# PSUM bank rotation for the attention scores in the last group: five banks in place of three

A Trainium2 kernel in raw Bass, reviewed for correctness before it was run.

## The reference

~~~python
import numpy as np
import jax
import jax.numpy as jnp
def _softmax(x, axis=-1):
    return jax.nn.softmax(x, axis=axis)
def _gelu(x):
    return jax.nn.gelu(x, approximate=True)
def _silu(x):
    return jax.nn.silu(x)
def _sigmoid(x):
    return jax.nn.sigmoid(x)
def _layernorm(x, axis=-1, eps=1e-05):
    m = jnp.mean(x, axis=axis, keepdims=True)
    v = jnp.var(x, axis=axis, keepdims=True)
    return (x - m) / jnp.sqrt(v + eps)
def _scatter_add(tgt, idx, src, axis=0):
    return tgt.at[idx].add(src)
def _segment_sum(src, seg, n):
    return jax.ops.segment_sum(src, seg, n)
kernel_name = 'mk_macaron_d1_jaxref_r8_8198d4'
def setup_inputs(seed: int=0):
    np.random.seed(seed)
    _w = jnp.asarray
    def _L0_attn_setup():
        import jax, jax.numpy as jnp
        import numpy as np
        EMBED_DIM = 256
        NUM_HEADS = 32
        NUM_KV_HEADS = 8
        HEAD_DIM = EMBED_DIM // NUM_HEADS
        KV_REPEAT = NUM_HEADS // NUM_KV_HEADS
        ROPE_BASE = 10000.0
        def rotate_half(x):
            x_even = x[..., ::2]
            x_odd = x[..., 1::2]
            return jnp.stack((-x_odd, x_even), axis=-1).reshape(x.shape)
        def rope_cos_sin(seq_len, dtype, start_pos=0):
            inv_freq = 1.0 / ROPE_BASE ** (jnp.arange(0, HEAD_DIM, 2, dtype=jnp.float32) / HEAD_DIM)
            pos = jnp.arange(start_pos, start_pos + seq_len, dtype=jnp.float32)
            freqs = jnp.outer(pos, inv_freq)
            cos = jnp.repeat(jnp.cos(freqs), 2, axis=-1).astype(dtype)
            sin = jnp.repeat(jnp.sin(freqs), 2, axis=-1).astype(dtype)
            return (cos[None, None], sin[None, None])
        key = jax.random.key(seed)
        ks = jax.random.split(key, 5)
        s = 0.02
        x = jax.random.normal(ks[0], (2, 256, EMBED_DIM), dtype=jnp.float32)
        Wq = jax.random.normal(ks[1], (EMBED_DIM, EMBED_DIM), dtype=jnp.float32) * s
        Wk = jax.random.normal(ks[2], (EMBED_DIM, NUM_KV_HEADS * HEAD_DIM), dtype=jnp.float32) * s
        Wv = jax.random.normal(ks[3], (EMBED_DIM, NUM_KV_HEADS * HEAD_DIM), dtype=jnp.float32) * s
        Wo = jax.random.normal(ks[4], (EMBED_DIM, EMBED_DIM), dtype=jnp.float32) * s
        return {'x': x, 'Wq': Wq, 'bq': jnp.zeros((EMBED_DIM,), jnp.float32), 'Wk': Wk, 'bk': jnp.zeros((NUM_KV_HEADS * HEAD_DIM,), jnp.float32), 'Wv': Wv, 'bv': jnp.zeros((NUM_KV_HEADS * HEAD_DIM,), jnp.float32), 'Wo': Wo, 'bo': jnp.zeros((EMBED_DIM,), jnp.float32)}
    _L0_attn_in = _L0_attn_setup()
    def _L0_ffn_setup():
        import jax, jax.numpy as jnp
        import numpy as np
        def _sparsify_2to4(h):
            B, S, I = h.shape
            g = h.reshape(B, S, I // 4, 4)
            a = jnp.abs(g)
            _, idx = jax.lax.top_k(a, 2)
            pos = jnp.arange(4)
            mask = (pos == idx[..., 0:1]) | (pos == idx[..., 1:2])
            return (g * mask.astype(g.dtype)).reshape(B, S, I)
        key = jax.random.key(seed)
        k1, k2, k3, k4 = jax.random.split(key, 4)
        B, S, H, I = (4, 256, 256, 1024)
        x = jax.random.normal(k1, (B, S, H), dtype=jnp.float32)
        w_gate = jax.random.normal(k2, (H, I), dtype=jnp.float32) / np.sqrt(H)
        w_up = jax.random.normal(k3, (H, I), dtype=jnp.float32) / np.sqrt(H)
        w_down = jax.random.normal(k4, (I, H), dtype=jnp.float32) / np.sqrt(I)
        return {'x': x, 'w_gate': w_gate, 'w_up': w_up, 'w_down': w_down}
    _L0_ffn_in = _L0_ffn_setup()
    _d = {'L0_attn_x': _L0_attn_in['x'], 'L0_attn_Wq': _L0_attn_in['Wq'], 'L0_attn_bq': _L0_attn_in['bq'], 'L0_attn_Wk': _L0_attn_in['Wk'], 'L0_attn_bk': _L0_attn_in['bk'], 'L0_attn_Wv': _L0_attn_in['Wv'], 'L0_attn_bv': _L0_attn_in['bv'], 'L0_attn_Wo': _L0_attn_in['Wo'], 'L0_attn_bo': _L0_attn_in['bo'], 'L0_ffn_w_gate': _L0_ffn_in['w_gate'], 'L0_ffn_w_up': _L0_ffn_in['w_up'], 'L0_ffn_w_down': _L0_ffn_in['w_down']}
    _x0 = _d['L0_attn_x']
    _d['L0_attn_x'] = jax.random.normal(jax.random.fold_in(jax.random.key(seed), 1), (2, 1024, 256), dtype=_x0.dtype)
    del _x0
    return _d
def reference(L0_attn_x, L0_attn_Wq, L0_attn_bq, L0_attn_Wk, L0_attn_bk, L0_attn_Wv, L0_attn_bv, L0_attn_Wo, L0_attn_bo, L0_ffn_w_gate, L0_ffn_w_up, L0_ffn_w_down):
    def _L0_attn_ref(x, Wq, bq, Wk, bk, Wv, bv, Wo, bo):
        import jax, jax.numpy as jnp
        import numpy as np
        EMBED_DIM = 256
        NUM_HEADS = 32
        NUM_KV_HEADS = 8
        HEAD_DIM = EMBED_DIM // NUM_HEADS
        KV_REPEAT = NUM_HEADS // NUM_KV_HEADS
        ROPE_BASE = 10000.0
        def rotate_half(x):
            x_even = x[..., ::2]
            x_odd = x[..., 1::2]
            return jnp.stack((-x_odd, x_even), axis=-1).reshape(x.shape)
        def rope_cos_sin(seq_len, dtype, start_pos=0):
            inv_freq = 1.0 / ROPE_BASE ** (jnp.arange(0, HEAD_DIM, 2, dtype=jnp.float32) / HEAD_DIM)
            pos = jnp.arange(start_pos, start_pos + seq_len, dtype=jnp.float32)
            freqs = jnp.outer(pos, inv_freq)
            cos = jnp.repeat(jnp.cos(freqs), 2, axis=-1).astype(dtype)
            sin = jnp.repeat(jnp.sin(freqs), 2, axis=-1).astype(dtype)
            return (cos[None, None], sin[None, None])
        B, T, C = x.shape
        q = (x @ Wq + bq).reshape(B, T, NUM_HEADS, HEAD_DIM).transpose(0, 2, 1, 3)
        k = (x @ Wk + bk).reshape(B, T, NUM_KV_HEADS, HEAD_DIM).transpose(0, 2, 1, 3)
        v = (x @ Wv + bv).reshape(B, T, NUM_KV_HEADS, HEAD_DIM).transpose(0, 2, 1, 3)
        cos, sin = rope_cos_sin(T, q.dtype, start_pos=0)
        q = q * cos + rotate_half(q) * sin
        k = k * cos + rotate_half(k) * sin
        k_rep = jnp.repeat(k, KV_REPEAT, axis=1)
        v_rep = jnp.repeat(v, KV_REPEAT, axis=1)
        scale = np.sqrt(HEAD_DIM).astype(np.float32)
        scores = jnp.einsum('bhqd,bhkd->bhqk', q, k_rep) / scale
        qpos = jnp.arange(T)[:, None]
        kpos = jnp.arange(T)[None, :]
        scores = jnp.where((kpos > qpos)[None, None], -jnp.inf, scores)
        attn = jax.nn.softmax(scores, axis=-1)
        out = jnp.einsum('bhqk,bhkd->bhqd', attn, v_rep)
        out = out.transpose(0, 2, 1, 3).reshape(B, T, C)
        return out @ Wo + bo
    def _L0_ffn_ref(x, w_gate, w_up, w_down):
        import jax, jax.numpy as jnp
        import numpy as np
        def _sparsify_2to4(h):
            B, S, I = h.shape
            g = h.reshape(B, S, I // 4, 4)
            a = jnp.abs(g)
            _, idx = jax.lax.top_k(a, 2)
            pos = jnp.arange(4)
            mask = (pos == idx[..., 0:1]) | (pos == idx[..., 1:2])
            return (g * mask.astype(g.dtype)).reshape(B, S, I)
        h = jax.nn.silu(jnp.einsum('bsh,hi->bsi', x, w_gate)) * jnp.einsum('bsh,hi->bsi', x, w_up)
        h_sparse = _sparsify_2to4(h)
        return jnp.einsum('bsi,ih->bsh', h_sparse, w_down)
    x = L0_attn_x
    x = x + 0.5 * _L0_ffn_ref(_layernorm(x, axis=-1), L0_ffn_w_gate, L0_ffn_w_up, L0_ffn_w_down)
    x = x + _L0_attn_ref(_layernorm(x, axis=-1), L0_attn_Wq, L0_attn_bq, L0_attn_Wk, L0_attn_bk, L0_attn_Wv, L0_attn_bv, L0_attn_Wo, L0_attn_bo)
    x = x + 0.5 * _L0_ffn_ref(_layernorm(x, axis=-1), L0_ffn_w_gate, L0_ffn_w_up, L0_ffn_w_down)
    return x
_drawn_inputs = setup_inputs
def setup_inputs(seed=0):
    import zlib
    import numpy as np
    out = dict(_drawn_inputs(seed))
    spreads = {'L0_attn_bq': (0.0, 0.8),
     'L0_attn_bk': (0.0, 0.8),
     'L0_attn_bv': (0.0, 0.285),
     'L0_attn_bo': (0.0, 0.1)}
    factors = {'L0_attn_Wq': 8.0, 'L0_attn_Wk': 8.0, 'L0_attn_Wv': 5.52}
    for name, (base, spread) in spreads.items():
        noise = np.random.default_rng([zlib.crc32(name.encode()), seed]).standard_normal(out[name].shape)
        drawn = base * np.exp(spread * noise) if base else spread * noise
        out[name] = jnp.asarray(drawn.astype(out[name].dtype))
    for name, factor in factors.items():
        out[name] = (out[name] * factor).astype(out[name].dtype)
    return out
~~~

## The kernel before

This version passed the check below.

Parts that the change does not touch are left out, as marked.

~~~python
import concourse.bass as bass
from concourse import mybir
from collections import namedtuple
from contextlib import ExitStack
F32 = mybir.dt.float32
F32R = mybir.dt.float32r
BF16 = mybir.dt.bfloat16
ALU = mybir.AluOpType
ACT = mybir.ActivationFunctionType
P = 128
EPS = 1e-5
ROPE_BASE = 10000.0
MASKED = -1.0e30
LOWEST = -3.0e38
def wait_apart(engine, sem, value, passed):
    engine.wait_ge(sem, value)
    engine.sem_inc(passed, 1)
def make_identity(pool, ident, signal):
    pool.memset(ident[:], 0.0).then_inc(signal, 1)
    pool.wait_ge(signal, 1)
    pool.affine_select(out=ident[:], in_=ident[:], compare_op=ALU.not_equal, fill=1.0, base=0,
                       pattern=[[-1, P]], channel_multiplier=1).then_inc(signal, 1)
# ... lines 23 to 64 left out
def banks(nc, groups):
    with ExitStack() as listed:
        return [[listed.enter_context(nc.psum_tensor(name, shape, F32)) for name, shape in group] for group in groups]
class NormedChunks:
    def __init__(self, nc, ctx, tag, x, ident, N, keep_all=False, region=None, xt_ps=None):
# ... lines 70 to 74 left out
        TPC, C, KT = self.TPC, self.C, self.KT
        def sb(name, shape, dt):
            if region is not None:
                return region.take(f"{tag}_{name}", shape, dt)
            return ctx.enter_context(nc.sbuf_tensor(f"{tag}_{name}", shape, dt))
        def sem(name):
            return ctx.enter_context(nc.semaphore(f"{tag}_{name}"))
# ... lines 82 to 90 left out
        self.xt_ps = xt_ps if xt_ps is not None else ctx.enter_context(nc.psum_tensor(f"{tag}_xt_ps", [P, KT, N], F32))
# ... lines 92 to 158 left out
class WeightLoads:
    def __init__(self, nc, ctx, tag, loads):
        self.loads = loads
        self.loaded = [ctx.enter_context(nc.semaphore(f"{tag}_loaded{n}")) for n in range(len(loads))]
        self.hi_ready = ctx.enter_context(nc.semaphore(f"{tag}_w_hi_ready"))
        self.ready = ctx.enter_context(nc.semaphore(f"{tag}_w_ready"))
# ... lines 165 to 178 left out
def ffn_programs(nc, ctx, tag, x, weights, tiles, first_loads=None, out_rows=None, joined=None, follower=None):
    _, TILES, C = x.shape
    KT = C // P
    wg, wu, wd = weights
    BLKS = wd[0].shape[1]
    J = 4
    N = 512
    TPC = N // P
    CHUNKS = TILES // TPC
    SPARSIFY_STEPS = 10
    HALVES = 2
    TPH = TPC // HALVES
    LAST = (CHUNKS * BLKS - 1) * J
# ... lines 192 to 194 left out
    def sem(name):
        return ctx.enter_context(nc.semaphore(f"{tag}_{name}"))
# ... lines 197 to 228 left out
    def tensor(pe):
        def gate_up(c, blk, j, first):
# ... lines 231 to 242 left out
            else:
                for w, ps in zip((wg, wu), gu[i]):
                    for k in range(KT):
                        last = normed.products(pe, c, k, [[part[:, k, blk, j, :] for part in w]], [ps[:]],
                                               first_use=(blk == 0 and j == 0 and w is wg))
                    last.then_inc(gate_done if w is wg else up_done, 1)
        def down_tile(blk, j, t):
            rows = slice(t * P, (t + 1) * P)
# ... lines 251 to 270 left out
        def last_down():
            for half in range(HALVES):
                for j in range(J):
                    pe.wait_ge(hi_ready, LAST + half * J + j + 1)
                    pe.wait_ge(lo_ready, LAST + half * J + j + 1)
                    for t in range(half * TPH, (half + 1) * TPH):
                        down_tile(BLKS - 1, j, t)
# ... lines 278 to 315 left out
    def scalar(act):
# ... lines 317 to 321 left out
        def last_high_part(half, j):
            act.wait_ge(hs_ready, LAST + half * J + j + 1)
            cols = slice(half * TPH * P, (half + 1) * TPH * P)
            act.activation(hs_hi[:, BLKS - 1, j, cols], hs[:, j, cols], ACT.Copy).then_inc(hi_ready, 1)
# ... lines 326 to 360 left out
        if follower:
            act.wait_ge(w_loads.ready, len(w_loads.loads))
            follower.high_weights(act)
        for c in range(1, CHUNKS - 1):
# ... lines 365 to 372 left out
    def vector(dve):
# ... lines 374 to 408 left out
        def low_part(blk, j):
            dve.wait_ge(hi_ready, LAST - J + j + 1)
            dve.tensor_tensor(hs_lo[:, blk, j, :], hs[:, j, :], hs_hi[:, blk, j, :].bitcast(F32), ALU.subtract).then_inc(lo_ready, 1)
        def last_keep(half, j):
# ... lines 413 to 417 left out
        def last_low_part(half, j):
            dve.wait_ge(hi_ready, LAST + half * J + j + 1)
            cols = slice(half * TPH * P, (half + 1) * TPH * P)
            dve.tensor_tensor(hs_lo[:, BLKS - 1, j, cols], hs[:, j, cols], hs_hi[:, BLKS - 1, j, cols].bitcast(F32),
# ... lines 422 to 497 left out
    def gpsimd(pool):
# ... lines 499 to 506 left out
        if first_loads:
            make_identity(pool, normed.ident, x_loads.ident_ready)
            pool.wait_ge(x_loads.ident_ready, 2)
            pool.tensor_copy(x_loads.ident_bf[:], normed.ident[:]).then_inc(x_loads.ident_ready, 1)
        if not joined:
            normed.inverse_deviation(pool, 0)
# ... lines 513 to 520 left out
    def sync(sp):
# ... lines 522 to 535 left out
        if follower:
            sp.wait_ge(w_loads.ready, len(w_loads.loads))
    return Programs(tensor, scalar, vector, gpsimd, sync)
def qkv_programs(nc, ctx, x, normed, FIRST, w_raw, raw_loaded, bias_cols, bv_row, cos_t, sin_t, q_rows, k_rows, v, group_rows, region, qk_ps, hooks):
    N = 512
    B_T = x.shape[1] * P
    CHUNKS = B_T // N
    QM = 2
    UNITS = QM + 1
    _, KVH, _, HD = v.shape
    KV = KVH * HD
    def sb(name, shape, dt):
        return region.take(f"qkv_{name}", shape, dt)
    def sem(name):
        return ctx.enter_context(nc.semaphore(f"qkv_{name}"))
    TPC, KT = normed.TPC, normed.KT
# ... lines 552 to 554 left out
    T = group_rows.T
# ... lines 556 to 577 left out
    PARTS = 2
# ... lines 579 to 707 left out
    def sync(sp):
# ... lines 709 to 722 left out
        FIRST_BATCH = T // N
        for c in range(FIRST_BATCH):
            store(c)
        group_rows.wait_stored(sp, FIRST_BATCH)
        sp.wait_ge(group_rows.filled, 2)
        group_rows.load_m(sp, 0)
        for c in range(FIRST_BATCH, CHUNKS):
            store(c)
            if c == FIRST_BATCH:
                group_rows.copy_s(sp, 0)
                sp.wait_ge(group_rows.filled, 4)
                group_rows.load_m(sp, 1)
    def banks_free(pe, bank):
# ... lines 736 to 741 left out
class GroupRows:
    LOADS = 2
    LANE = 64
    def __init__(self, nc, ctx, region, q_rows, k_rows, T, HD):
        HEADS, KVH = q_rows.shape[0] // HD, k_rows.shape[0] // HD
# ... lines 747 to 756 left out
        self.filled = ctx.enter_context(nc.semaphore("rows_filled"))
        self.s_loaded = [ctx.enter_context(nc.semaphore(f"s_loaded{e}")) for e in range(2)]
        self.m_loaded = [ctx.enter_context(nc.semaphore(f"m_loaded{e}")) for e in range(2)]
        self.stored = [[ctx.enter_context(nc.semaphore(f"rows_stored{u}_{part}")) for part in range(2)] for u in range(3)]
# ... lines 761 to 780 left out
class Output:
    def __init__(self, nc, ctx, late, hole, x, wo_rows, inverse_rows, KVH, QPK, HD, T, N, y_banks):
        self.x, self.wo_rows, self.KVH, self.QPK, self.HD, self.T, self.N = x, wo_rows, KVH, QPK, HD, T, N
        _, TILES, C = x.shape
# ... lines 785 to 788 left out
        KT = self.KT
        assert QPK * 32 == P and KT == 2 and TILES * P == 2 * T
        tokens = TILES * P
        def sem(name):
            return ctx.enter_context(nc.semaphore(f"out_{name}"))
# ... lines 794 to 855 left out
    def store_inverse(self, sp, b):
        sp.wait_ge(self.inverted, self.PIECES * (b + 1))
        first = self.QC * self.HEADS
        rows = slice(0, first) if b == 0 else slice(first, first + self.QC * self.PER_K)
        count = rows.stop - rows.start
        sp.dma_start(self.inverse_rows[rows], self.den_rows[rows][:, None, :].to_broadcast([count, self.HD, self.N]))\
# ... lines 862 to 869 left out
    def split(self, pool, n):
        b, k, qc = self.EARLY[n]
        chunks = len([c for c in self.EARLY if c[0] == b])
        pool.wait_ge(self.spread_done[b], 16 * chunks)
        cols = self.columns(b, qc)
# ... lines 875 to 901 left out
    def project(self, pe, pair):
        b, qc = divmod(pair // 2, self.QC)
        if pair == 0:
            pe.wait_ge(self.wo_lo_ready, 1)
        pe.wait_ge(self.lo_ready, len(self.EARLY) if b else self.KT * (qc + 1))
        if b == 1:
            pe.wait_ge(self.last_lo_ready, qc + 1)
        if pair >= 2:
            pe.wait_ge(self.y_added, pair - 1)
        for half in range(2):
            rows = slice((2 * pair + half) * P, (2 * pair + half + 1) * P)
            n = 0
            for k in range(self.KT):
                for at, wo in ((self.at_hi, self.wo[0]), (self.at_hi, self.wo[1]), (self.at_lo, self.wo[0])):
                    last = pe.matmul(self.y_ps[pair % 2][:, half, :], at[:, k, rows], wo[:, k, :],
                                     start=(half == 0 and n == 0), stop=(n == 3 * self.KT - 1), skip_group_check=True)
                    n += 1
        last.then_inc(self.y_done, 1)
    def add(self, dve, pair, x_biased):
        dve.wait_ge(x_biased, 2 * pair + 2)
        dve.wait_ge(self.y_done, pair + 1)
        rows = self.x[:, 2 * pair:2 * pair + 2, :].rearrange("p t c -> p (t c)")
        dve.tensor_tensor(rows, self.y_ps[pair % 2][:].rearrange("p t c -> p (t c)"), rows, ALU.add).then_inc(self.y_added, 1)
def attention_programs(nc, ctx, group_rows, v, region, s_ps, m_ps, o_ps, output, normed, ident_bf, x, bo_row, T, HD, earlier):
    q, k, m_loaded = group_rows.q, group_rows.k, group_rows.m_loaded
    s_lane, m_lane = group_rows.s_lane, group_rows.m_lane
    ROWS = group_rows.ROWS
    SHIFT = 2
    KVH = v.shape[1]
    B = x.shape[1] * P // T
    GROUPS = B * KVH
    QPK = group_rows.QPK
    KB = T // P
    N = 512
    QC = T // N
    TPC = N // P
    SCALE = 1.0 / float(HD) ** 0.5
    assert QPK == 4 and QC == 2 and GROUPS % 2 == 0 and ROWS + SHIFT <= group_rows.LANE
    S_UNITS = []
    for qc in range(QC):
        full = [(kb, 0, N, 0) for kb in range(TPC * qc)]
        ends = [(TPC * qc + i, i * P, N - i * P, i * P) for i in range(TPC)]
        joined = (ends[3][0], ends[3][1], P, 0)
        S_UNITS += [(qc, [piece]) for piece in full + ends[:1]] + [(qc, [ends[2]]), (qc, [ends[1], joined])]
    SU = len(S_UNITS)
    SPAN = [slice(min(at for *_, at in pieces), N) for _, pieces in S_UNITS]
    MASKS = [[at for kb, _, _, at in pieces if kb >= TPC * qc] for qc, pieces in S_UNITS]
    DIAGONAL = [u for u in range(SU) if MASKS[u]]
    CHUNK_FIRST = [[q for q, _ in S_UNITS].index(qc) for qc in range(QC)]
    CHUNK_LAST = [first - 1 for first in CHUNK_FIRST[1:]] + [SU - 1]
    M_UNITS = [(t, h, kc, min(N, (t + 1) * P - kc * N)) for t in range(KB) for kc in range(t // TPC + 1)
               for h in range(QPK)]
    MU = len(M_UNITS)
    MU_HALF = TPC * QPK
    def fills(half):
# ... lines 957 to 960 left out
        shared = [three_one[0], twos[0], *three_one[1:3], twos[1], three_one[3]]
        narrow, count = len(shared), len(whole) + len(shared)
        for i in range(count):
            turn = i * narrow // count != (i + 1) * narrow // count
            yield (shared if turn else whole).pop(0)
    M_FILLS = [*fills(M_UNITS[:MU_HALF]), *fills(M_UNITS[MU_HALF:])]
    M_UNITS = [unit for fill in M_FILLS for unit in fill]
    FILL_AT = [i for i, fill in enumerate(M_FILLS) for _ in fill]
    FILL_FIRST = [FILL_AT.index(i) for i in range(len(M_FILLS))]
    FILL_LAST = [first + len(fill) - 1 for first, fill in zip(FILL_FIRST, M_FILLS)]
    COLUMNS = [slice(0, unit[3]) if unit is fill[0] else slice(N - unit[3], N) for fill in M_FILLS for unit in fill]
    assert len(M_UNITS) == MU and all(sum(unit[3] for unit in fill) == N for fill in M_FILLS)
    AHEAD = 2
    M_BANKS = 4
    S_BANKS = 3
    LAST = GROUPS - 1
    ORDER = ("smmmssvsmsmmsmvsmstmmsmssmvmsssmm"
             "mmsmvmsmsmsmvsmsmsmvsmsmmsvsmssms"
             "msmmmsmmsvssmmmsmvssmmmmtssmsmvsmm")
    FIRST_MAXIMA = 16
    FIRST_TURNS = (26, 11)
    LEAD_IN = 1
    FIRST_HEADS = (AHEAD + LEAD_IN) * QPK
    assert [ORDER.count(kind) for kind in "smtv"] == [SU * QPK, MU, QC, SU]
    def steps(g):
        count = dict.fromkeys("smtv", 0)
        for kind in ORDER:
# ... lines 988 to 995 left out
            elif kind == "t":
                n += (g + 1) * QC
                taken = n >= GROUPS * QC
            else:
                n += g * SU
                taken = n < LEAD_IN
            if not taken:
                yield kind, n
    first_steps = [*(("m", n) for n in range(FIRST_TURNS[0])), ("t", 0), *(("m", n) for n in range(FIRST_TURNS[0], MU + FIRST_TURNS[1])),
                   ("t", 1), *(("m", n) for n in range(MU + FIRST_TURNS[1], MU + FIRST_MAXIMA))]
    RING = [step for step in first_steps + [step for g in range(GROUPS) for step in steps(g) if step[0] in "mt"]
            if step[0] == "t" or step[1] % MU in FILL_FIRST]
    RING_BANK = {step: i % M_BANKS for i, step in enumerate(RING)}
    BANK_USER = dict(zip(RING[M_BANKS:], RING))
    def turn_bank(n):
        return RING_BANK["t", n]
    def unit_bank(n):
        return RING_BANK["m", n - n % MU + FILL_FIRST[FILL_AT[n % MU]]]
    def sb(name, shape, dt):
        return region.take(f"att_{name}", shape, dt)
    def sem(name):
        return ctx.enter_context(nc.semaphore(f"att_{name}"))
    vs = [sb(f"vs{e}", [P, KB, 32], F32) for e in range(2)]
    probs = [sb(f"probs{i}", [P, QPK, N], F32) for i in range(5)]
    causal = sb("causal", [P, N], F32)
    scratch = [sb(f"scratch{i}", [P, N], BF16) for i in range(M_BANKS)]
# ... lines 1022 to 1026 left out
    sums = [sb(f"sums{qc}", [P, N], F32) for qc in range(QC)]
    bo = sb("bo", [P, x.shape[2]], F32)
    t_ps = [ps[:QPK * SHIFT, :N // 2].bitcast(BF16) for ps in m_ps]
    masks_ready = sem("masks_ready")
    ones_ready = sem("ones_ready")
    s_loaded = group_rows.s_loaded
    shift_loaded = [sem(f"shift_loaded{i}") for i in range(QC)]
    bo_loaded = sem("bo_loaded")
    v_staged = sem("v_staged")
    m_done = sem("m_done")
    m_taken = sem("m_taken")
    top_ready = sem("top_ready")
    high_ready = sem("high_ready")
    shift_ready = sem("shift_ready")
    t_done = sem("t_done")
    shift_t_ready = sem("shift_t_ready")
    s_done = sem("s_done")
    exp_done = sem("exp_done")
    masked = sem("masked")
    pv_done = sem("pv_done")
    o_taken = sem("o_taken")
    passed = sem("passed")
    x_biased = sem("x_biased")
    banks_free, v_ready = earlier
    WEIGHTS_AT = 2
    FIRST_SCORES = M_BANKS
    assert FIRST_SCORES in FILL_FIRST
    S_FROM = 38
    STAGE_AT = LEAD_IN
    assert FIRST_HEADS <= (MU - S_FROM + 1) // 2 + FIRST_TURNS[1]
    PAIR_AFTER = {1: 0, 2: 1, 5: 2, 6: 3}
    TURN_AFTER = 7
    INVERT = {GROUPS // 2 + 2: 0, GROUPS // 2 + 6: 1}
    INVERT_AT = (6, 12, 18, 24)
    SPLIT = {GROUPS // 2 + 3: (0, 1), GROUPS // 2 + 4: (2, 3), GROUPS // 2 + 6: (4, 5)}
    def wait_bank(pe, step):
        if step in BANK_USER:
            kind, n = BANK_USER[step]
            if kind == "m":
                pe.wait_ge(m_taken, n - n % MU + FILL_LAST[FILL_AT[n % MU]] + 1)
            else:
                pe.wait_ge(shift_t_ready, n + 1)
    def maximum_scores(pe, n):
        g, m = divmod(n, MU)
        t, h, kc, cols = M_UNITS[m]
        if m == 0:
            pe.wait_ge(m_loaded[g % 2], 16 * 2 * (g // 2 + 1))
        wait_bank(pe, ("m", n))
        pe.matmul(m_ps[unit_bank(n)][:, COLUMNS[m]], q[g % 2][m_lane, h, t * P:(t + 1) * P],
                      k[g % 2][m_lane, kc * N:kc * N + cols],
                  start=True, stop=True).then_inc(m_done, 1)
    def turn_shift(pe, n):
        pe.wait_ge(shift_ready, n + 1)
        wait_bank(pe, ("t", n))
        for t in range(TPC):
            last = pe.transpose(t_ps[turn_bank(n)][:, t * P:(t + 1) * P],
                                shift[n % QC][:, t, :, :].rearrange("p h s -> p (h s)"), ident_bf[:])
        last.then_inc(t_done, 1)
    def first_scores(pe):
        banks_free(pe, "m")
        for n in range(FIRST_SCORES):
            maximum_scores(pe, n)
    def tensor(pe):
        def s_head(n):
            g, u, h = n // (SU * QPK), n // QPK % SU, n % QPK
            qc, pieces = S_UNITS[u]
            if h == 0 and u == 0:
                pe.wait_ge(s_loaded[g % 2], 16 * 2 * (g // 2 + 1))
            if h == 0 and u in CHUNK_FIRST:
                pe.wait_ge(shift_loaded[qc], 16 * QPK * (g + 2 if g == LAST else g + 1))
            if n >= S_BANKS:
                pe.wait_ge(exp_done, n - S_BANKS + 1)
            lane = m_lane if g == LAST and h % 2 else s_lane
            for kb, q0, w, at in pieces:
                last = pe.matmul(s_ps[n % S_BANKS][:, at:at + w], k[g % 2][lane, kb * P:(kb + 1) * P],
                                 q[g % 2][lane, h, qc * N + q0:qc * N + q0 + w], start=True, stop=True)
            last.then_inc(s_done, 1)
        def value_unit(g, u):
            qc, pieces = S_UNITS[u]
            n = g * SU + u
            if u == 0:
                pe.wait_ge(v_staged, g + 1)
            if u in CHUNK_FIRST:
                pe.wait_ge(o_taken, QC * g + qc)
            pe.wait_ge(exp_done, QPK * (n + 1))
            if u in DIAGONAL:
                pe.wait_ge(masked, g * sum(map(len, MASKS)) + sum(map(len, MASKS[:u + 1])))
            for kb, q0, w, at in pieces:
                for h in range(QPK):
                    last = pe.matmul(o_ps[32 * h:32 * (h + 1), q0:q0 + w], vs[g % 2][:, kb, :],
                                     probs[u % len(probs)][:, h, at:at + w],
                                     start=(u in CHUNK_FIRST), stop=(u in CHUNK_LAST), skip_group_check=True)
            last.then_inc(pv_done, 1)
        def group(g):
            for kind, n in steps(g):
                if kind == "s":
                    s_head(n)
                elif kind == "m":
                    maximum_scores(pe, n)
                elif kind == "t":
                    turn_shift(pe, n)
                else:
                    u = n % SU
                    value_unit(g, u)
                    if g == LAST and u in PAIR_AFTER:
                        if PAIR_AFTER[u] == 0:
                            pe.wait_ge(m_taken, GROUPS * MU)
                            pe.wait_ge(shift_t_ready, GROUPS * QC)
                        output.project(pe, PAIR_AFTER[u])
                    if g == LAST and u == TURN_AFTER:
                        normed.transpose(pe, 0)
        pe.sem_inc(pv_done, len(probs))
        heads = 0
        for kind, n in first_steps[FIRST_SCORES:]:
# ... lines 1141 to 1143 left out
            maximum_scores(pe, n)
            if n >= MU or (n >= S_FROM and (n - S_FROM) % 2 == 0):
                if heads == 0:
                    banks_free(pe, "s")
# ... lines 1148 to 1150 left out
        for u in range(LEAD_IN):
            value_unit(0, u)
        for g in range(GROUPS):
            group(g)
    def m_unit(dve, g, m):
        t, h, kc, n = M_UNITS[m]
        bank, at = unit_bank(g * MU + m), COLUMNS[m]
        top_of = maxima[:, h, t, kc:kc + 1]
        if m in FILL_FIRST:
            wait_apart(dve, m_done, g * MU + FILL_LAST[FILL_AT[m]] + 1, passed)
        if kc == t // TPC:
            dve.tensor_tensor_reduce(out=scratch[bank][:, at], in0=m_ps[bank][:, at], in1=causal[:, N - n:], scale=1.0,
                                     scalar=LOWEST, op0=ALU.add, op1=ALU.max, accum_out=top_of).then_inc(m_taken, 1)
        else:
            dve.tensor_reduce(top_of, m_ps[bank][:, at], mybir.AxisListType.X, ALU.max).then_inc(m_taken, 1)
    def first_maxima(dve):
        dve.memset(maxima[:], LOWEST).then_inc(passed, 1)
# ... lines 1168 to 1171 left out
    def vector(dve):
        def join_maxima(g):
            dve.wait_ge(m_taken, (g + 1) * MU)
            dve.wait_ge(shift_ready, QC * g)
            dve.tensor_reduce(top[:], maxima[:, :, TPC:, :].rearrange("p h t k -> p t h k"), mybir.AxisListType.X, ALU.max)\
                .then_inc(top_ready, 1)
        def group(g):
            for m in range(MU):
                if g and m == 0:
                    dve.wait_ge(shift_ready, QC * (g - 1) + 1)
# ... lines 1182 to 1185 left out
            join_maxima(g)
        for g in range(GROUPS):
            group(g)
        output.add(dve, 0, x_biased)
        output.add(dve, 1, x_biased)
        tiles_ready(dve, 0)
        normed.statistics(dve, 0)
        normed.normalise(dve, 0)
        for piece in range(output.PIECES):
            output.last_invert(dve, 0, piece)
        output.add(dve, 2, x_biased)
        output.last_split(dve, 0)
        output.add(dve, 3, x_biased)
        normed.both_parts(dve, 0)
    def scalar(act):
        def exponentials(n):
            u, h = n // QPK % SU, n % QPK
            if h == 0:
                act.wait_ge(pv_done, n // QPK + 1)
            act.wait_ge(s_done, n + 1)
            act.activation(probs[u % len(probs)][:, h, SPAN[u]], s_ps[n % S_BANKS][:, SPAN[u]], ACT.Exp,
                           scale=SCALE).then_inc(exp_done, 1)
        def take_shift(n):
            act.wait_ge(t_done, n + 1)
            act.wait_ge(shift_loaded[n % QC], 16 * QPK * (n // QC))
            act.activation(shift_t[n % QC], t_ps[turn_bank(n)], ACT.Copy).then_inc(shift_t_ready, 1)
        def take_sums(g, qc):
            act.wait_ge(pv_done, g * SU + CHUNK_LAST[qc] + 1 + len(probs))
            if g:
                output.wait_stored(act, g - 1, qc)
            act.activation(sums[qc][:], o_ps[:], ACT.Copy).then_inc(o_taken, 1)
        take_shift(0)
        for n in range(FIRST_HEADS):
            exponentials(n)
        take_shift(1)
        ended = []
        for g in range(GROUPS):
            for kind, n in steps(g):
                if kind == "s":
                    exponentials(n)
                    if ended:
                        take_sums(*ended.pop())
                elif kind == "t":
                    take_shift(n)
                elif kind == "v" and n % SU in CHUNK_LAST:
                    ended.append((g, CHUNK_LAST.index(n % SU)))
        take_sums(*ended.pop())
        act.wait_ge(o_taken, QC * GROUPS)
        output.store(act, sums, LAST, QC - 1, numerators=False)
    def gpsimd(pool):
        def mask(g, u):
            wait_apart(pool, exp_done, QPK * (g * SU + u + 1), passed)
            for at in MASKS[u]:
                blk = probs[u % len(probs)][:, :, at:at + P]
                pool.affine_select(out=blk, in_=blk, compare_op=ALU.is_ge, fill=0.0, base=0,
                                   pattern=[[0, QPK], [1, P]], channel_multiplier=-1).then_inc(masked, 1)
# ... lines 1242 to 1246 left out
        def add_bias(g):
            tile = x[:, g:g + 1, :].rearrange("p a c -> p (a c)")
            pool.tensor_tensor(tile, tile, bo[:], ALU.add).then_inc(x_biased, 1)
        def split_maxima(g, qc):
            if qc:
                pool.wait_ge(top_ready, g + 1)
                whole = top[:]
            else:
                pool.wait_ge(m_taken, g * MU + MU_HALF)
                whole = maxima[:, :, :TPC, 0].rearrange("p h t -> p t h")
            pool.tensor_copy(shift[qc][:, :, :, 0], whole).then_inc(high_ready, 1)
# ... lines 1258 to 1260 left out
        def mask_behind(n):
            g, u = n // (SU * QPK), n // QPK % SU
            if n % QPK == QPK - 1 and u in DIAGONAL:
                mask(g, u)
                if u == CHUNK_LAST[0]:
# ... lines 1266 to 1268 left out
                    for chunk in SPLIT.get(g, ()):
                        output.split(pool, chunk)
                    if g == LAST:
                        normed.inverse_deviation(pool, 0)
        def group(g):
            for kind, n in steps(g):
# ... lines 1275 to 1280 left out
                elif kind == "v" and n % SU == STAGE_AT and g < LAST:
                    pool.wait_ge(pv_done, g * SU + len(probs))
                    stage_values(g + 1)
        for e in range(2):
# ... lines 1285 to 1303 left out
    def sync(sp):
        LOADS = group_rows.LOADS
        load_m = group_rows.load_m
        def load_shift(g, qc):
            sp.wait_ge(shift_t_ready, QC * g + qc + 1)
            for lane in (s_lane, m_lane) if g == LAST else (s_lane,):
                rows = slice(lane.start + ROWS, lane.start + ROWS + SHIFT)
# ... lines 1311 to 1316 left out
        def next_m(g):
            sp.wait_ge(s_loaded[g % 2], 16 * LOADS * (g // 2 + 1))
            sp.wait_ge(m_done, MU * (g + 1))
            if g + 2 == KVH:
                group_rows.wait_stored(sp, GROUPS // KVH * QC)
            load_m(sp, g + 2)
        def group(g):
            if g < LAST:
                sp.wait_ge(s_done, QPK * SU * g)
                group_rows.copy_s(sp, g + 1)
                load_shift(g + 1, 0)
# ... lines 1328 to 1338 left out
            store_sums(g, 1)
        sp.dma_start(bo[:], bo_row.partition_broadcast(P)).then_inc(bo_loaded, 16)
        load_shift(0, 0)
        load_shift(0, 1)
# ... lines 1343 to 1345 left out
    def take_bank(pe):
        pe.wait_ge(o_taken, GROUPS * QC)
    def y_free(pe):
        pe.wait_ge(output.y_added, len(PAIR_AFTER) * B)
    def project(pe, blk, j):
        pair = {(0, 0): 4, (0, 1): 5, (1, 1): 6, (1, 3): 7}.get((blk, j))
# ... lines 1352 to 1371 left out
def build(nc, x_in, w_qkv, bias_cols, bv, w_o, bo, w_gate, w_up, w_down, cos_t, sin_t, out, HD=8, SPLIT=4):
    B, T, C = x_in.shape
    TILES = B * T // P
    HID = w_gate.shape[1]
    KT, BLKS, J = C // P, HID // 512, 4
    FIRST = 512 // P
    KV = bv.shape[0]
    KVH = KV // HD
    with ExitStack() as ctx:
        def sb(name, shape, dt, on=ctx):
            return on.enter_context(nc.sbuf_tensor(name, shape, dt))
        x = sb("x", [P, TILES, C], F32)
        ident = sb("ident", [P, P], F32)
        ident_bf = sb("ident_bf", [P, P], BF16)
        parts = ("hi", "lo")
        wg = [sb(f"wg_{n}", [P, KT, BLKS, J, P], F32R) for n in parts]
# ... lines 1388 to 1391 left out
        q_rows = nc.dram_tensor("q_rows", [C, SPLIT, B * T], F32).ap()
        k_rows = nc.dram_tensor("k_rows", [KV, SPLIT, B * T], F32).ap()
        inverse_rows = nc.dram_tensor("inverse_rows", [3 * P // 4, HD, FIRST * P], F32).ap()
        N = FIRST * P
        bottom = next_free(nc)
        low = Region(nc, bottom)
        qkv_raw = low.take("qkv_raw", [P, KT, w_qkv.shape[1]], F32)
        v_at = low.at
        v = low.take("v", [P, KVH, TILES, HD], F32)
        group_rows = GroupRows(nc, ctx, low, q_rows, k_rows, T, HD)
        above = low.at
        end = nc.sbuf_usable_end // 32 * 32
        late_at = end - 4 * (2 * KT * TILES * P + 2 * KT * C)
        (xt1,), (gate10, up10, gate11, up11), (y1,) = banks(nc, [
            [("ffn1_xt_ps", [P, KT, N])], [(f"ffn1_{w}{i}", [P, N]) for i in range(2) for w in ("gate", "up")],
            [("ffn1_y_ps", [P, FIRST, C])]])
        _, qk = banks(nc, [[("qkv_unused", [P, KT, N])],
                           [(f"qkv_{w}{u}", [P, N]) for u in range(3) for w in ("plain", "swapped")]])
        qk_ps = [qk[2 * u:2 * u + 2] for u in range(3)]
        m_ps, s_ps, (o_ps,) = banks(nc, [[(f"att_m_ps{i}", [P, N]) for i in range(4)], [(f"att_s_ps{i}", [P, N]) for i in range(3)],
                                         [("att_o_ps", [P, N])]])
        _, out_ps = banks(nc, [[("out_unused", [P, KT, N])], [(f"out_y_ps{i}", [P, 2, C]) for i in range(2)]])
        (xt2,), (y2,), (gate20, up20, gate21, up21) = banks(nc, [
            [("ffn2_xt_ps", [P, KT, N])], [("ffn2_y_ps", [P, FIRST, C])],
            [(f"ffn2_{w}{i}", [P, N]) for i in range(2) for w in ("gate", "up")]])
        kept = Region(nc, v_at)
        raw = Region(nc, above)
        raw_g, raw_u = (raw.take(f"raw_{n}", [P, BLKS, KT, 512], F32) for n in ("g", "u"))
        raw_d = raw.take("raw_d", [P, BLKS, J, C], F32)
        usual = Region(nc, raw.at)
        normed1 = NormedChunks(nc, ctx, "ffn1", x, ident, N, xt_ps=xt1, region=usual)
        homes1 = Homes(usual, dict.fromkeys(("ffn1_silu", "ffn1_hs", "ffn1_hs_hi", "ffn1_hs_lo"), kept))
        loads = []
        for b in range(BLKS):
            for w, raw_w, (hi, lo) in ((w_gate, raw_g, wg), (w_up, raw_u, wu)):
                loads.append((w.rearrange("(k p) n -> p k n", p=P)[:, :, b * 512:(b + 1) * 512], raw_w[:, b],
                              raw_w[:, b].rearrange("p k (q j) -> p k j q", j=J), hi[:, :, b], lo[:, :, b]))
# ... lines 1429 to 1431 left out
        qkv_raw_loaded = ctx.enter_context(nc.semaphore("qkv_raw_loaded"))
        x_loads = XLoads([(x[:, :FIRST], x_rows[:, :FIRST]), (x[:, FIRST:], x_rows[:, FIRST:])],
                         ctx.enter_context(nc.semaphore("ident_ready")), ident_bf,
# ... lines 1435 to 1438 left out
        between = {"fills": []}
        qkv, follower, earlier = qkv_programs(nc, ctx, x, normed1, TILES // FIRST, qkv_raw[:], qkv_raw_loaded, bias_cols, bv, cos_t, sin_t,
                                              q_rows, k_rows, v, group_rows, qkv_homes, qk_ps, between)
        assert weights_home.at <= raw.at and turned_home.at <= end
        ffn1 = ffn_programs(nc, ctx, "ffn1", x, (wg, wu, wd), Tiles(normed1, homes1, [[gate10, up10], [gate11, up11]], y1),
                            first_loads=(x_loads, WeightLoads(nc, ctx, "ffn1", loads)), follower=follower)
        assert kept.at <= above and usual.at <= end
        hole = Region(nc, bottom)
        m_hole, s_hole = (Region(nc, group_rows.at[e]) for e in range(2))
        normed2 = NormedChunks(nc, ctx, "ffn2", x, ident, N, xt_ps=xt2,
                               region=Homes(hole, {"ffn2_xn": m_hole, "ffn2_xt_hi": m_hole, "ffn2_xt_lo": m_hole}))
        late_hole = Region(nc, hole.at)
        att_region = Region(nc, above)
        late = Region(nc, late_at)
        output = Output(nc, ctx, late, hole, x, w_o.rearrange("(k p) n -> p k n", p=P), inverse_rows, KVH, C // HD // KVH, HD, T, N, out_ps)
        attention, before_groups, first_scores, first_maxima, hooks = attention_programs(
            nc, ctx, group_rows, v, att_region, s_ps, m_ps, o_ps, output, normed2, ident_bf, x, bo, T, HD, earlier)
        between["fills"] += [lambda pool: group_rows.fill_q(pool, 0),
                    lambda pool: (group_rows.fill_k(pool, 0), before_groups(pool)),
                    lambda pool: (group_rows.fill_q(pool, 1), group_rows.fill_k(pool, 1))]
        between["first_scores"], between["first_maxima"] = first_scores, first_maxima
        assert att_region.at <= late_at
        homes2 = Homes(s_hole, {**dict.fromkeys(("ffn2_silu", "ffn2_rank", "ffn2_both_low", "ffn2_tilt"), late_hole), "ffn2_hs": m_hole})
        ffn2 = ffn_programs(nc, ctx, "ffn2", x, (wg, wu, wd), Tiles(normed2, homes2, [[gate20, up20], [gate21, up21]], y2),
                            out_rows=out_rows, joined=Joined(*hooks))
        assert late_hole.at <= group_rows.at[0] and m_hole.at <= group_rows.at[1] and s_hole.at <= late_at
        run(nc, ctx, ffn1, qkv, attention, ffn2)
def rope_tables(T, HD):
    import numpy as np
    inverse = (1.0 / np.float32(ROPE_BASE) ** (np.arange(0, HD, 2, dtype=np.float32) / np.float32(HD))).astype(np.float32)
    angles = np.outer(np.arange(T, dtype=np.float32), inverse).astype(np.float32)
    cos = np.repeat(np.cos(angles), 2, axis=1).T
    sin = np.repeat(np.sin(angles), 2, axis=1).T * np.tile(np.array([[-1.0], [1.0]], np.float32), (HD // 2, 1))
    return (np.ascontiguousarray(np.tile(cos, (P // HD, 1)), dtype=np.float32),
            np.ascontiguousarray(np.tile(sin, (P // HD, 1)), dtype=np.float32))
def swapped(a):
    return a.reshape(*a.shape[:-1], -1, 2)[..., ::-1].reshape(a.shape)
def kernel(**inputs):
# ... lines 1477 to 1481 left out
    B, T, C = x.shape
    HD = 8
# ... lines 1484 to 1488 left out
    cos_t, sin_t = rope_tables(T, HD)
    arrays = {"x": x, "w_qkv": w_qkv, "bias_cols": bias_cols, "bv": a["attn_bv"], "w_o": a["attn_Wo"], "bo": a["attn_bo"],
              "w_gate": a["ffn_w_gate"], "w_up": a["ffn_w_up"], "w_down": a["ffn_w_down"], "cos_t": cos_t, "sin_t": sin_t}
    nc = bacc.Bacc("TRN2", target_bir_lowering=False, num_devices=1)
    arrays = {f"in_{name}": np.ascontiguousarray(value) for name, value in arrays.items()}
    args = [nc.dram_tensor(name, value.shape, mybir.dt.from_np(value.dtype), kind="ExternalInput").ap()
            for name, value in arrays.items()]
    out = nc.dram_tensor("out", x.shape, F32, kind="ExternalOutput").ap()
# ... lines 1497 to 1500 left out
~~~

## The change

In the last group no running maxima are left to compute, so the PSUM banks that held them stand idle. The change lends two of them, `m_spare`, to the score heads from `FIVE_FROM` on, so TensorE can run five heads ahead of ScalarE's exponentials and not three. The first lent bank is entered only after every maximum and every shift transpose has been taken. After that each head waits for the exponential that last read its bank.

~~~diff
--- before.py
+++ after.py
@@ -921,9 +921,9 @@
         dve.wait_ge(x_biased, 2 * pair + 2)
         dve.wait_ge(self.y_done, pair + 1)
         rows = self.x[:, 2 * pair:2 * pair + 2, :].rearrange("p t c -> p (t c)")
         dve.tensor_tensor(rows, self.y_ps[pair % 2][:].rearrange("p t c -> p (t c)"), rows, ALU.add).then_inc(self.y_added, 1)
-def attention_programs(nc, ctx, group_rows, v, region, s_ps, m_ps, o_ps, output, normed, ident_bf, x, bo_row, T, HD, earlier):
+def attention_programs(nc, ctx, group_rows, v, region, s_ps, m_ps, m_spare, o_ps, output, normed, ident_bf, x, bo_row, T, HD, earlier):
     q, k, m_loaded = group_rows.q, group_rows.k, group_rows.m_loaded
     s_lane, m_lane = group_rows.s_lane, group_rows.m_lane
     ROWS = group_rows.ROWS
     SHIFT = 2
@@ -1058,8 +1058,12 @@
     TURN_AFTER = 7
     INVERT = {GROUPS // 2 + 2: 0, GROUPS // 2 + 6: 1}
     INVERT_AT = (6, 12, 18, 24)
     SPLIT = {GROUPS // 2 + 3: (0, 1), GROUPS // 2 + 4: (2, 3), GROUPS // 2 + 6: (4, 5)}
+    FIVE_FROM = (LAST * SU + AHEAD) * QPK
+    FIVE = [*m_spare, *(s_ps[(FIVE_FROM + i) % S_BANKS] for i in range(S_BANKS))]
+    def s_bank(n):
+        return s_ps[n % S_BANKS] if n < FIVE_FROM else FIVE[(n - FIVE_FROM) % len(FIVE)]
     def wait_bank(pe, step):
         if step in BANK_USER:
             kind, n = BANK_USER[step]
             if kind == "m":
@@ -1093,13 +1097,18 @@
             if h == 0 and u == 0:
                 pe.wait_ge(s_loaded[g % 2], 16 * 2 * (g // 2 + 1))
             if h == 0 and u in CHUNK_FIRST:
                 pe.wait_ge(shift_loaded[qc], 16 * QPK * (g + 2 if g == LAST else g + 1))
-            if n >= S_BANKS:
+            if n == FIVE_FROM:
+                pe.wait_ge(m_taken, GROUPS * MU)
+                pe.wait_ge(shift_t_ready, GROUPS * QC)
+            elif n > FIVE_FROM + 1:
+                pe.wait_ge(exp_done, n - len(FIVE) + 1)
+            elif S_BANKS <= n < FIVE_FROM:
                 pe.wait_ge(exp_done, n - S_BANKS + 1)
             lane = m_lane if g == LAST and h % 2 else s_lane
             for kb, q0, w, at in pieces:
-                last = pe.matmul(s_ps[n % S_BANKS][:, at:at + w], k[g % 2][lane, kb * P:(kb + 1) * P],
+                last = pe.matmul(s_bank(n)[:, at:at + w], k[g % 2][lane, kb * P:(kb + 1) * P],
                                  q[g % 2][lane, h, qc * N + q0:qc * N + q0 + w], start=True, stop=True)
             last.then_inc(s_done, 1)
         def value_unit(g, u):
             qc, pieces = S_UNITS[u]
@@ -1202,9 +1211,9 @@
             u, h = n // QPK % SU, n % QPK
             if h == 0:
                 act.wait_ge(pv_done, n // QPK + 1)
             act.wait_ge(s_done, n + 1)
-            act.activation(probs[u % len(probs)][:, h, SPAN[u]], s_ps[n % S_BANKS][:, SPAN[u]], ACT.Exp,
+            act.activation(probs[u % len(probs)][:, h, SPAN[u]], s_bank(n)[:, SPAN[u]], ACT.Exp,
                            scale=SCALE).then_inc(exp_done, 1)
         def take_shift(n):
             act.wait_ge(t_done, n + 1)
             act.wait_ge(shift_loaded[n % QC], 16 * QPK * (n // QC))
@@ -1409,8 +1418,9 @@
                            [(f"qkv_{w}{u}", [P, N]) for u in range(3) for w in ("plain", "swapped")]])
         qk_ps = [qk[2 * u:2 * u + 2] for u in range(3)]
         m_ps, s_ps, (o_ps,) = banks(nc, [[(f"att_m_ps{i}", [P, N]) for i in range(4)], [(f"att_s_ps{i}", [P, N]) for i in range(3)],
                                          [("att_o_ps", [P, N])]])
+        m_spare = m_ps[:2]
         _, out_ps = banks(nc, [[("out_unused", [P, KT, N])], [(f"out_y_ps{i}", [P, 2, C]) for i in range(2)]])
         (xt2,), (y2,), (gate20, up20, gate21, up21) = banks(nc, [
             [("ffn2_xt_ps", [P, KT, N])], [("ffn2_y_ps", [P, FIRST, C])],
             [(f"ffn2_{w}{i}", [P, N]) for i in range(2) for w in ("gate", "up")]])
@@ -1451,9 +1461,9 @@
         att_region = Region(nc, above)
         late = Region(nc, late_at)
         output = Output(nc, ctx, late, hole, x, w_o.rearrange("(k p) n -> p k n", p=P), inverse_rows, KVH, C // HD // KVH, HD, T, N, out_ps)
         attention, before_groups, first_scores, first_maxima, hooks = attention_programs(
-            nc, ctx, group_rows, v, att_region, s_ps, m_ps, o_ps, output, normed2, ident_bf, x, bo, T, HD, earlier)
+            nc, ctx, group_rows, v, att_region, s_ps, m_ps, m_spare, o_ps, output, normed2, ident_bf, x, bo, T, HD, earlier)
         between["fills"] += [lambda pool: group_rows.fill_q(pool, 0),
                     lambda pool: (group_rows.fill_k(pool, 0), before_groups(pool)),
                     lambda pool: (group_rows.fill_q(pool, 1), group_rows.fill_k(pool, 1))]
         between["first_scores"], between["first_maxima"] = first_scores, first_maxima
~~~

## The check

The check is the build for the chip, then a run in the instruction-level simulator with its race detector on. The run must end, and the outputs must be finite and agree with the reference within bounds. The ways it can end:

A. it passes
B. a data race: two accesses to the same memory (SBUF, PSUM or DRAM) that nothing orders, a PSUM bank conflict among them
C. a semaphore race: a wait that different increments can meet, or an increment or clear that is not ordered with a wait and can change what the wait sees
D. deadlock or hang: instructions wait on each other for ever, whether the build finds the cycle, the simulator stops, or the run times out
E. NaN or inf turns up in an output or on the way
F. wrong values: finite, but they differ from the reference by more than the check allows
G. a read of memory that was never written or still holds another tile's data, or an access out of bounds
H. the build refuses the kernel: no space, an operand or instruction that the hardware rules do not allow, or a check of the builder such as low-precision accumulation
I. the chip stops the program with an error

## The review, before the run

**Numbers.** T = 1024, QC = 2, GROUPS = 16, SU = 3 + 7 = 10, QPK = 4, MU = 48. `FIVE_FROM` = (150 + 2)·4 = 608, and the last head is 639. 608 % 3 = 2, so `FIVE` = [m0, m1, s2, s0, s1].

**Hand-over from three banks to five.**
- Heads 608 and 609 take m0 and m1 behind `m_taken >= 768` and `shift_t_ready >= 32`. These cover DVE's reads of the maxima and ACT's reads of the `t_ps` views.
- Head 610 takes s2, last used by head 605. Its wait is `exp_done >= 606`, which is exact.
- Heads 611 and 612 follow 606 and 607 with waits of 607 and 608. Head 613 reuses m0 with a wait of 609. All are right.
- TensorE and ScalarE both index through `s_bank(n)`, so they agree on the bank.

**Deadlock.** The new wait stands at the first step of group 15. The maxima and turns for group 15 are all issued by the end of group 14's steps. The second turn already depends on `join_maxima(15)`, so `m_taken` reaches 768 without anything from group 15. ACT takes that shift inside its own group 14 steps. No cycle found.

**Output projection.** `out_unused` covers banks 0 and 1, so `out_y_ps0/1` are banks 2 and 3. Lending only `m_ps[:2]` avoids them. Pairs 0 to 3 are safe.

**Second user of the lent banks.** `ffn2_xt_ps` is `[P, KT, N]` F32, 4 KiB per partition, allocated first after the earlier list is released. It therefore occupies banks 0 and 1, exactly `m_ps[:2]`. It is written while attention still runs: `if g == LAST and u == TURN_AFTER: normed.transpose(pe, 0)`, with `TURN_AFTER = 7`. Before the change, pair 0's waits on the maxima and shifts made those banks free for good. Now scores keep entering them.

Counting `ORDER`, 31 `s` steps precede the eighth `v`, so heads 608 to 638 are issued before value unit 7 and the transpose. Late heads fall as follows:
- 633 → m0, 634 → m1
- 638 → m0 (30 % 5 = 0)
- 639 → m1 (31 % 5 = 1), issued just after the transpose

What TensorE knows about ScalarE at the transpose:
- `value_unit(15, 7)` waits for `exp_done >= 632`.
- Head 638 waited for `exp_done >= 634`, so only exponentials through head 633 are known finished.
- The exponentials of 634 in bank 1 and 638 in bank 0 may still be pending or running.
- The transpose's input comes from DVE's `normed.normalise(dve, 0)`, which follows pairs 0 and 1. That chain does not order those late exponentials.

TensorE can therefore overwrite scores that ScalarE has yet to read, in the same bank and partitions. The Trainium skill's PSUM page says such simultaneous access is not arbitrated: it raises a collision error, and readers mostly get wrong data.

The other direction fails too. Head 639 waits only for `exp_done >= 635`, then writes all 512 columns of bank 1 (unit 9 spans 0 to N). That is the second half of the transposed activations. DVE reads them in `normed.both_parts(dve, 0)`, and nothing makes head 639 wait for that read. Since TensorE runs in order, half of `xt` would be lost and the values would be wrong as well. The race detector should report the unordered accesses before any comparison of outputs.

The transpose body is not shown. A wait inside it on `exp_done` would be needed to save head 638, and no such semaphore is visibly passed to `NormedChunks`. Even that would not protect `xt` from head 639.

**Other checks.** Banks s0 to s2 pass to ffn2 behind the last value unit's wait for `exp_done` >= 640, which follows all exponentials. Shapes, spans and dtypes are unchanged. Every score column that is read is written first.

**Least trusted place.** `normed.transpose(pe, 0)` after unit 7, against heads 634, 638 and 639 in `m_spare`.

A 3%, B 90%, C 1%, D 1%, E 1%, F 3%, G 1%, H 0%, I 0%

Forecast: B

## The result

The version failed with a data race.

~~~text
PsumBankConflict: PSUM bank conflict (core 0): PE WRITE(ffn2_xt_ps) and the earlier Activation READ(att_m_ps1) both use PSUM bank 1, partitions 0-31, and nothing orders them: the earlier instruction is Activation instruction #833 and engine PE is only synchronized with Activation instructions through #832. Two engines may not access one 2048-byte PSUM bank within the same 32-partition quadrant at the same time, reads included and whether or not their bytes overlap (here partitions 0-127 on Activation and 0-127 on PE): the bank is one single-ported RAM per partition and the hardware does not arbitrate. On trn2 the NEFF runs to completion and NRT reports TRAINIUM_NC_ERROR_TYPE_PSUM_COLLISION (NRT_EXEC_COMPLETED_WITH_ERR, code 1004), a colliding read can return corrupted data and a colliding Activation or DVE write is mostly dropped; measured for every pairing of a PE write, an Activation read or write and a DVE read or write in one block, clean across quadrants and across banks. Order the two with a semaphore wait, or put them on different banks. (neuron-cc's scheduler fences such pairs, in a pass concourse does not run; Tile serializes the accesses to each PSUM bank.)
Prior Instruction I-8466 : ACT Activation wait:S[att_s_done]>=635 out=[dt.float32@att_probs3_110_set+1280:[[2048, 128], [1, 256]]] in=[dt.float32@att_m_ps1_set+256:[[512, 128], [1, 256]], 0, 0.35355339059327373, 0] func=ActivationFunctionType.Exp  update:S[att_exp_done]++1
Current Instruction I-5525 :  PE Matmult out=[dt.float32@ffn2_xt_ps_set+512:[[1024, 128], [1, 128]]] in=[dt.float32@ident_set:[[128, 128], [1, 128]], dt.float32@ffn2_xn_94_set+128:[[1024, 128], [1, 128]]] start_tensor_calc=True stop_tensor_calc=True is_transpose=True tile_size=(128, 128) tile_position=(0, 0) 
~~~

## The repair

A later version passed the same check. Against the failing version:

~~~diff
--- before.py
+++ after.py
@@ -1053,22 +1053,27 @@
     assert FIRST_SCORES in FILL_FIRST
     S_FROM = 38
     STAGE_AT = LEAD_IN
     assert FIRST_HEADS <= (MU - S_FROM + 1) // 2 + FIRST_TURNS[1]
     PAIR_AFTER = {1: 0, 2: 1, 5: 2, 6: 3}
     TURN_AFTER = 7
     INVERT = {GROUPS // 2 + 2: 0, GROUPS // 2 + 6: 1}
     INVERT_AT = (6, 12, 18, 24)
     SPLIT = {GROUPS // 2 + 3: (0, 1), GROUPS // 2 + 4: (2, 3), GROUPS // 2 + 6: (4, 5)}
-    FIVE_FROM = (LAST * SU + AHEAD) * QPK
-    FIVE = [*m_spare, *(s_ps[(FIVE_FROM + i) % S_BANKS] for i in range(S_BANKS))]
-    def s_bank(n):
-        return s_ps[n % S_BANKS] if n < FIVE_FROM else FIVE[(n - FIVE_FROM) % len(FIVE)]
+    FIVE_HEADS = range((LAST * SU + AHEAD) * QPK, (LAST * SU + TURN_AFTER + 1) * QPK)
+    s_all = [*s_ps, *m_spare]
+    S_BANK, S_USER = [], []
+    last_user = {bank: bank - S_BANKS if bank < S_BANKS else -2 * S_BANKS + bank for bank in range(len(s_all))}
+    for n in range(GROUPS * SU * QPK):
+        bank = min(range(len(s_all) if n in FIVE_HEADS else S_BANKS), key=last_user.get)
+        S_BANK.append(bank)
+        S_USER.append(last_user[bank])
+        last_user[bank] = n
     def wait_bank(pe, step):
         if step in BANK_USER:
             kind, n = BANK_USER[step]
             if kind == "m":
                 pe.wait_ge(m_taken, n - n % MU + FILL_LAST[FILL_AT[n % MU]] + 1)
             else:
                 pe.wait_ge(shift_t_ready, n + 1)
     def maximum_scores(pe, n):
         g, m = divmod(n, MU)
@@ -1092,28 +1097,26 @@
             maximum_scores(pe, n)
     def tensor(pe):
         def s_head(n):
             g, u, h = n // (SU * QPK), n // QPK % SU, n % QPK
             qc, pieces = S_UNITS[u]
             if h == 0 and u == 0:
                 pe.wait_ge(s_loaded[g % 2], 16 * 2 * (g // 2 + 1))
             if h == 0 and u in CHUNK_FIRST:
                 pe.wait_ge(shift_loaded[qc], 16 * QPK * (g + 2 if g == LAST else g + 1))
-            if n == FIVE_FROM:
+            if S_USER[n] >= 0:
+                pe.wait_ge(exp_done, S_USER[n] + 1)
+            elif S_BANK[n] >= S_BANKS:
                 pe.wait_ge(m_taken, GROUPS * MU)
                 pe.wait_ge(shift_t_ready, GROUPS * QC)
-            elif n > FIVE_FROM + 1:
-                pe.wait_ge(exp_done, n - len(FIVE) + 1)
-            elif S_BANKS <= n < FIVE_FROM:
-                pe.wait_ge(exp_done, n - S_BANKS + 1)
             lane = m_lane if g == LAST and h % 2 else s_lane
             for kb, q0, w, at in pieces:
-                last = pe.matmul(s_bank(n)[:, at:at + w], k[g % 2][lane, kb * P:(kb + 1) * P],
+                last = pe.matmul(s_all[S_BANK[n]][:, at:at + w], k[g % 2][lane, kb * P:(kb + 1) * P],
                                  q[g % 2][lane, h, qc * N + q0:qc * N + q0 + w], start=True, stop=True)
             last.then_inc(s_done, 1)
         def value_unit(g, u):
             qc, pieces = S_UNITS[u]
             n = g * SU + u
             if u == 0:
                 pe.wait_ge(v_staged, g + 1)
             if u in CHUNK_FIRST:
                 pe.wait_ge(o_taken, QC * g + qc)
@@ -1206,19 +1209,19 @@
         output.last_split(dve, 0)
         output.add(dve, 3, x_biased)
         normed.both_parts(dve, 0)
     def scalar(act):
         def exponentials(n):
             u, h = n // QPK % SU, n % QPK
             if h == 0:
                 act.wait_ge(pv_done, n // QPK + 1)
             act.wait_ge(s_done, n + 1)
-            act.activation(probs[u % len(probs)][:, h, SPAN[u]], s_bank(n)[:, SPAN[u]], ACT.Exp,
+            act.activation(probs[u % len(probs)][:, h, SPAN[u]], s_all[S_BANK[n]][:, SPAN[u]], ACT.Exp,
                            scale=SCALE).then_inc(exp_done, 1)
         def take_shift(n):
             act.wait_ge(t_done, n + 1)
             act.wait_ge(shift_loaded[n % QC], 16 * QPK * (n // QC))
             act.activation(shift_t[n % QC], t_ps[turn_bank(n)], ACT.Copy).then_inc(shift_t_ready, 1)
         def take_sums(g, qc):
             act.wait_ge(pv_done, g * SU + CHUNK_LAST[qc] + 1 + len(probs))
             if g:
                 output.wait_stored(act, g - 1, qc)
~~~

## Why

**The fault.** The change puts late score heads into banks that already had a later owner. `m_spare = m_ps[:2]` is banks 0 and 1, and `ffn2_xt_ps`, `[P, KT, N]` in F32, occupies those same two banks. TensorE writes it while attention still runs, at `if g == LAST and u == TURN_AFTER: normed.transpose(pe, 0)`.

Before the change, the waits at pair 0 (`m_taken` and `shift_t_ready`) closed these banks for good. After it, `FIVE[(n - FIVE_FROM) % len(FIVE)]` keeps feeding them up to head 639.

**How the message comes about.**
- The prior instruction waits for `att_s_done` >= 635, so it is the exponential of head 634.
- Its output offset 1280 in `probs3` is 2·512 + 256. That is h = 2 of unit 8 in group 15, whose span starts at column 256: 600 + 8·4 + 2 = 634.
- (634 − 608) % 5 = 1, so it reads `att_m_ps1`, bank 1.
- 31 `s` steps precede the eighth `v` in `ORDER`, so heads 608 to 638 are issued before value unit 7 and the transpose. This takes the first `s` of group 15 as head 608. The lines of `steps` that say so are left out, but `FIRST_HEADS` and `FIVE_FROM` agree with it.
- `value_unit` for u = 7 waits for `exp_done` >= 4·158 = 632. Head 638 waits for `exp_done` >= 638 − 5 + 1 = 634, which covers heads through 633.

So head 634's exponential is the first ScalarE instruction unknown to TensorE. The message says the same: it is #833, and TensorE is synchronized through #832. The transpose then writes `ffn2_xt_ps` at +512, the first column of bank 1.

**What lay behind it, not run.** Head 638 sits in bank 0 and its scores are open to the same transpose. Head 639 goes into bank 1 after the transpose, waits only for `exp_done` >= 635, and writes all 512 columns. No shown line makes it wait for DVE's `normed.both_parts(dve, 0)`, so it can overwrite half of the transposed activations before they are read.

**The repair.** The curing line is the upper end of `FIVE_HEADS`: (150 + 7 + 1)·4 = 632. Heads 632 to 639 choose only among the three `s_ps` banks. By the table, the last heads in the spare banks are 628 and 629. Value unit 7's wait for 632 exponentials stands just before the transpose and covers both.

This is a cure and not a silenced check. The late readers are gone from banks 0 and 1, and head 639 no longer writes there.

The tables `S_BANK` and `S_USER` come with it. On the way back from five banks to three, the distance to a bank's previous head changes:
- Head 632 follows 627.
- Head 633 follows 630.
- Head 634 follows 631.

The old formula `n - len(FIVE) + 1` would be too weak from 633 on. `pe.wait_ge(exp_done, S_USER[n] + 1)` is exact throughout.

The second `m_taken`/`shift_t_ready` wait, now also at head 609, adds nothing, since TensorE is in order behind head 608. Replacing `s_bank(n)` with `s_all[S_BANK[n]]` is bookkeeping.

**Not settled.** The message does not name bank 0. The body of `normed.transpose` is left out. Head 638's exponential may simply not have executed yet when bank 0 was written. The run stopped at the first conflict, so the damage from head 639 was never seen.

## On a chip

Yes. The Trainium skill's PSUM page says that a TensorE write meeting a ScalarE read in the same bank and quadrant is not arbitrated: it raises the collision error and the reader mostly gets wrong data. By the code, even without an exact overlap in time, the transpose can replace scores not yet read, and head 639 would overwrite half of `ffn2_xt_ps`; neither was run on a chip.

## The review in hindsight

The review was right in cause, place and letter. The deciding step was asking who owns the lent banks next: it mapped `ffn2_xt_ps` onto `m_ps[:2]` and then counted the `s` steps of `ORDER` before the eighth `v`.

Its figure, "only exponentials through head 633 are known finished", is the tool's #832 against #833, and head 634 in bank 1 is the reader the tool names. It also listed head 638 in bank 0 and head 639 against `both_parts`. The run stopped before either could show, so those remain supported by the code alone.

One small gap: the step numbering of group 15 rests on lines of `steps` that are left out, and the review used it without saying so. The message is consistent with that numbering.

## What to carry to other kernels

When idle PSUM banks are lent to a new user, list every later tensor that shares those banks, not only the earlier ones, and find the first write of each. A wait that once retired a bank for good stops doing so when new accesses are issued after it.
Count which is the last borrower issued before the next owner's write, and check that the writer's own waits cover that borrower's reader. Check also whether any borrower is issued after that write, while the owner's data is still to be read. When a rotation changes its number of banks, derive each wait from the bank's actual previous user, because a fixed distance can fail at the change.
